# A change to a kernel

A Trainium2 kernel in raw Bass. Each change is traced through the code before it is run; then its result is given, and at the end why.

## The inputs

From the reference program:

~~~python
kernel_name = 'mk_xattn_ffn_d4_seqx_r8_f832e8'
~~~

The reference program's inputs, by name, type and shape:

~~~text
x: float32 [8, 256, 128]
ctx_768: float32 [8, 512, 96]
L0_xattn_Wq: float32 [128, 128]
L0_xattn_bq: float32 [128]
L0_xattn_Wk: float32 [96, 128]
L0_xattn_bk: float32 [128]
L0_xattn_Wv: float32 [96, 128]
L0_xattn_bv: float32 [128]
L0_xattn_Wo: float32 [128, 128]
L0_xattn_bo: float32 [128]
L0_xattn_ln_gamma: float32 [128]
L0_xattn_ln_beta: float32 [128]
L0_ffn_ln_g: float32 [128]
L0_ffn_ln_b: float32 [128]
L0_ffn_rW: float32 [128, 8]
L0_ffn_rb: float32 [8]
L0_ffn_W1: float32 [8, 128, 256]
L0_ffn_b1: float32 [8, 256]
L0_ffn_W2: float32 [8, 256, 128]
L0_ffn_b2: float32 [8, 128]
L1_xattn_W_d2v: float32 [128, 96]
L1_xattn_b_d2v: float32 [128]
L1_xattn_W_img: float32 [128, 128]
L1_xattn_b_img: float32 [128]
L1_xattn_W_txt: float32 [128, 128]
L1_xattn_b_txt: float32 [128]
L1_xattn_W_att0: float32 [64, 128]
L1_xattn_b_att0: float32 [64]
L1_xattn_W_att1: float32 [64, 128]
L1_xattn_b_att1: float32 [64]
L1_xattn_W_f1: float32 [512, 256]
L1_xattn_b_f1: float32 [512]
L1_xattn_W_f2: float32 [128, 512]
L1_xattn_b_f2: float32 [128]
L1_ffn_ln_g: float32 [128]
L1_ffn_ln_b: float32 [128]
L1_ffn_attn_w: float32 [128, 128]
L1_ffn_attn_b: float32 [128]
L1_ffn_gate_w: float32 [128, 8]
L1_ffn_w1: float32 [8, 128, 512]
L1_ffn_b1: float32 [8, 512]
L1_ffn_w2: float32 [8, 512, 128]
L1_ffn_b2: float32 [8, 128]
L1_ffn_next_w: float32 [128, 128]
L1_ffn_next_b: float32 [128]
L2_xattn_Wq: float32 [128, 512]
L2_xattn_Wk: float32 [96, 512]
L2_xattn_Wv: float32 [96, 512]
L2_xattn_Wo: float32 [512, 128]
L2_xattn_bo: float32 [128]
L2_ffn_W_Q: float32 [128, 128]
L2_ffn_W_K: float32 [128, 128]
L2_ffn_W_O: float32 [128, 128]
L2_ffn_W_inv: float32 [128, 128]
L2_ffn_V_fwd: float32 [8, 128, 64]
L2_ffn_W_fwd: float32 [8, 128, 64]
L2_ffn_U_fwd: float32 [8, 128, 64]
L2_ffn_b_fwd: float32 [8, 128]
L2_ffn_V_inv: float32 [8, 128, 64]
L2_ffn_W_inv_exp: float32 [8, 128, 64]
L2_ffn_U_inv: float32 [8, 128, 64]
L2_ffn_b_inv: float32 [8, 128]
L2_ffn_router_w1: float32 [128, 128]
L2_ffn_router_b1: float32 [128]
L2_ffn_router_w2: float32 [8, 128]
L2_ffn_router_b2: float32 [8]
L2_ffn_alpha_bi: float32 []
L2_ffn_expert_bias: float32 [8]
L3_xattn_Wq: float32 [128, 1024]
L3_xattn_Wk: float32 [96, 1024]
L3_xattn_Wv: float32 [96, 1024]
L3_xattn_Wo: float32 [1024, 128]
L3_xattn_bo: float32 [128]
L3_ffn_Wr: float32 [128, 8]
L3_ffn_br: float32 [8]
L3_ffn_W1: float32 [8, 128, 128]
L3_ffn_b1: float32 [8, 128]
L3_ffn_W2: float32 [8, 128, 128]
L3_ffn_b2: float32 [8, 128]
~~~

## The kernel

This version passes the check below. Parts that the changes do not touch are left out, as marked.

~~~python
from collections import namedtuple
from contextlib import ExitStack
import concourse.bass as bass
import numpy as np
from concourse import mybir
F32 = mybir.dt.float32
F32R = mybir.dt.float32r
BF16 = mybir.dt.bfloat16
I32 = mybir.dt.int32
ALU = mybir.AluOpType
ACT = mybir.ActivationFunctionType
AX = mybir.AxisListType
P = 128
B, T, D = 8, 256, 128
S, DC = 512, 96
N = B * T
TILES = N // P
TPB = T // P
KT = S // P
EPS = 1e-5
E = 8
MAGIC = 12582912.0
C_ID = 0
# ... lines 24 to 42 left out
    def __init__(self, engine, sem, per_turn=0):
        self.engine, self.sem, self.per_turn = engine, sem, per_turn
# ... lines 45 to 54 left out
class Scope:
    to_clear = []
    ended = []
    def __init__(self, nc, ctx, name):
        self.nc, self.ctx, self.name = nc, ctx, name
    def sb(self, name, shape, dtype=F32):
        return self.ctx.enter_context(self.nc.sbuf_tensor(f"{self.name}_{name}", shape, dtype))
    def ps(self, name, shape=(P, 512), dtype=F32):
        return self.ctx.enter_context(self.nc.psum_tensor(f"{self.name}_{name}_ps", list(shape), dtype))
    def sem(self, name):
        sem = self.ctx.enter_context(self.nc.semaphore(f"{self.name}_{name}"))
        Scope.to_clear.append(sem.num)
        return sem
    def sems(self, names):
        return namedtuple("Semaphores", names)(*[self.sem(n) for n in names])
    def block(self):
        return self.ctx.enter_context(self.nc.Block())
def end_stage():
    assert not set(Scope.to_clear) & set(Scope.ended)
    Scope.ended[:] = sorted(set(Scope.to_clear))
    Scope.to_clear.clear()
def clear_ended(e):
    runs = []
    for n in Scope.ended:
        if runs and runs[-1][1] == n:
            runs[-1][1] = n + 1
        else:
            runs.append([n, n + 1])
    for first, end in runs:
        e.sem_clear(range(first, end))
# ... lines 85 to 87 left out
def keep_busy(e, g, out, times):
    for _ in range(times):
        e.matmul(out[:, 0:P], g.ident, g.ident, start=True, stop=True)
# ... lines 91 to 137 left out
    def gpsimd(self, e, b):
        for n in range(self.norms):
            e.wait_ge(self.var_ready, self.norms * b + n + 1)
            e.tensor_tensor(self.rstd[:, :], self.var[:, :], self.g.neg_half[:, 0:self.tiles],
                            ALU.pow).then_inc(self.rstd_ready, 1)
# ... lines 143 to 147 left out
class Ahead:
# ... lines 149 to 182 left out
    def gpsimd(self, e, n):
        e.wait_ge(self.var_ready, n + 1)
        e.tensor_tensor(self.rstd[:, :], self.var[:, :], self.g.neg_half[:, 0:self.tiles], ALU.pow).then_inc(self.rstd_ready, 1)
# ... lines 186 to 206 left out
    def keep(self, e, n, out, src):
        e.wait_ge(self.z_turned, n + 1)
        e.activation(out, src, ACT.Copy).then_inc(self.z_kept, 1)
# ... lines 210 to 212 left out
class SplitWeights:
# ... lines 214 to 222 left out
    def scalar_high(self, e):
        e.wait_ge(self.loaded, 16 * len(self.names))
        for n in self.names:
            hi, lo = self.g.split[n]
            e.activation(hi[:, :], self.raw[n][:, :], ACT.Copy).then_inc(self.w_hi_ready, 1)
# ... lines 228 to 232 left out
    def low(self, e):
        for i, n in enumerate(self.names):
# ... lines 235 to 312 stand in the diff
    STEPS = GROUPS * KT
    STACK = 4 * D
# ... lines 315 to 320 stand in the diff
        cT = s.sb("cT", [DC + 1, S])
        k_square = s.sb("k_square", [P, KT, D])
# ... lines 323 to 351 left out
        sc = [s.ps(f"scores{i}", (P, 2 * 512)) for i in range(2)]
        pvps = [s.ps(f"pv{i}") for i in range(2)]
        work = [s.ps(f"work{i}") for i in range(2)]
        names = ["v_padded", "ident_ready", "slots_ready", "c_fixed", "zT_ready", "k_projected", "v_projected", "q_projected",
                 "k_kept", "v_kept", "qp_ready", "k_squared", "q_squared", "k_summed", "q_summed", "residual_next_ready", "residual_ready", "k_clamped", "q_clamped",
                 "k_scale_next", "k_scale_ready", "q_norm_ready", "k_hi_ready", "k_lo_ready", "qn_ready", "q_hi_ready",
                 "q_lo_ready", "k_turned", "q_turned", "kS_ready", "qS_ready", "v_low_ready",
# ... lines 359 to 369 stand in the diff
            return parts[:, :, first:first + step + 1:step, :]
# ... lines 371 to 376 stand in the diff
                turn(b)
            turn(B - 2)
            turn(B - 1)
        def parts(b):
            if isinstance(b, int):
                return b > 0, b + 1 < B, b + 2 < B
# ... lines 383 to 389 stand in the diff
            def keep_v(b, low):
                done = 12 if low else 16
# ... lines 392 to 394 left out
                rows = v_rows[:, :, :].rearrange("p t (h d) -> p t h d", d=HD)[:, :, h, :]
                ones = bcast(g.ones[:, 0:1].unsqueeze(2).unsqueeze(3), list(rows.shape))
                e.tensor_tensor(v[:, :, h, 0:HD], rows, ones, ALU.mult).then_inc(m.v_low_ready if low else m.v_high_ready, 1)
# ... lines 398 to 413 left out
            def keep_residual(b):
                wait(e, m.y_kept, b)
                e.wait_ge(m.residual_next_ready, b + 1)
                e.tensor_tensor(residual[:, :, :], residual_next[:, :, :],
                                bcast(g.ones[:, 0:1].unsqueeze(2), [P, TPB, D]), ALU.mult).then_inc(m.residual_ready, 1)
            def k_scales(b):
                e.wait_ge(m.k_clamped, b + 1)
                e.tensor_tensor(kscale_next[:, :], kclamped[:, :], g.neg_half[:, 0:KT], ALU.pow).then_inc(m.k_scale_next, 1)
            def q_norms(b):
                e.wait_ge(m.q_clamped, b + 1)
                e.tensor_tensor(qnorm[:, :], qclamped[:, :], g.neg_half[:, 0:TPB], ALU.pow).then_inc(m.q_norm_ready, 1)
            def finish(b):
                e.wait_ge(m.yvar_ready, b + 1)
                e.tensor_tensor(yrstd[:, :], yvar[:, :], g.neg_half[:, 0:TPB], ALU.pow).then_inc(m.yrstd_ready, 1)
# ... lines 428 to 436 left out
            def first_chunk():
# ... lines 438 to 440 left out
                e.tensor_tensor(f.rstd[:, :], f.var[:, :], g.neg_half[:, 0:2 * CT], ALU.pow).then_inc(m.first_rstd_ready, 1)
                e.wait_ge(m.first_rstd_ready, 1)
                e.tensor_tensor(f.base_scale[:, :], f.rstd[:, CT:2 * CT], g.ones[:, 0:CT], ALU.add).then_inc(m.first_base_ready, 1)
                e.tensor_tensor(f.base_shift[:, :], f.neg_mean[:, :], f.rstd[:, CT:2 * CT], ALU.mult).then_inc(m.first_base_ready, 1)
            def split_w1(first, end):
                f = g.l0_first
                e.wait_ge(g.weights_loaded, 16 * len(g.loads))
                for x in range(first, end):
                    e.tensor_copy(f.w1_hi[:, x, :], g.l0_w1[:, x, :]).then_inc(m.w1_hi_ready, 1)
                    e.wait_ge(m.w1_hi_ready, x + 1)
                    e.tensor_tensor(f.w1_lo[:, x, :], g.l0_w1[:, x, :], f.w1_hi[:, x, :], ALU.subtract).then_inc(m.w1_lo_ready, 1)
            def turn(b):
                before, after, after_that = parts(b)
# ... lines 454 to 465 left out
                if before:
# ... lines 467 to 473 left out
                    k_scales(b + 1)
                if after_that:
# ... lines 476 to 483 stand in the diff
            e.wait_ge(m.qn_ready, TPB)
            square_k(0)
            k_scales(0)
            e.memset(v[:, :, :, :], 0.0).then_inc(m.v_padded, 1)
            e.wait_ge(m.v_padded, 1)
# ... lines 489 to 494 stand in the diff
            turns(e, turn)
            finish(B - 1)
            update(B - 1)
            e.wait_ge(m.w1_lo_ready, E)
            e.wait_ge(m.x_updated, 3 * B)
        @block.tensor
        def _(e):
            last_item = [None, None]
            def bank(n, kind, b, i=0):
                before = last_item[n % 2]
# ... lines 505 to 510 stand in the diff
                            "q": ((m.qp_ready, c + 1),),
                            "k_turned": ((m.kS_ready, GROUPS * c + j + 1),),
                            "q_turned": ((m.qS_ready, 2 * c + j + 1),),
                            "pv": ((m.o_ready, GROUPS * c + j + 1),),
                            "o": ((m.oT_ready, c + 1),),
                            "out": ((m.y_kept, c + 1),)}[kept]:
# ... lines 517 to 522 stand in the diff
                if not isinstance(b, int) or b > 0:
                    e.wait_ge(m.c_fixed, b + 1)
                for t in range(KT):
                    last = e.matmul(w[:, t * P:(t + 1) * P], context[:, t * P:(t + 1) * P], g.l0_wk[:, :], start=True, stop=True)
                last.then_inc(m.k_projected, 1)
            def values(n, b):
                w = bank(n, "v", b)
# ... lines 530 to 532 left out
            def tokens(n, b):
                front.tensor(e, b, bank(n, "z", b))
# ... lines 535 to 556 left out
            def turn_pv(n, b, grp):
                w = bank(n, "pv", b, grp)
                e.wait_ge(m.pv_kept, GROUPS * b + grp + 1)
                for i in range(TPB):
                    last = e.transpose(w[:, i * P:(i + 1) * P], pv[:, i * P:(i + 1) * P], g.ident)
                last.then_inc(m.pv_turned, 1)
            def turn_o(n, b):
                w = bank(n, "o", b)
                e.wait_ge(m.o_ready, GROUPS * b + GROUPS)
                for i in range(TPB):
                    last = e.transpose(w[:, i * P:(i + 1) * P], o[:, i, :], g.ident)
                last.then_inc(m.o_turned, 1)
            def output(n, b):
                w = bank(n, "out", b)
                e.wait_ge(m.oT_ready, b + 1)
# ... lines 572 to 577 stand in the diff
                if t == 0:
                    e.wait_ge(m.kS_ready, GROUPS * b + grp + 1)
                    e.wait_ge(m.qS_ready, 2 * b + grp // 2 + 1)
                for half in range(2):
                    rows = slice(64 * half, 64 * half + 64)
                    last = e.matmul(sc[n % 2][:, half * 512:half * 512 + 512], kS[rows, grp, t * P:(t + 1) * P],
                                    qS[rows, grp, :, :], start=True, stop=True, tile_position=(64 * half, 0))
                last.then_inc(m.scores_ready, 1)
            def weighted(b, n):
# ... lines 587 to 594 left out
                for j in range(GH):
                    last = e.matmul(pvps[grp % 2][32 * j:32 * j + 32, 0:T], v[:, t, GH * grp + j, :],
# ... lines 597 to 599 left out
            def between(b, n):
                before, after, after_that = parts(b)
                if n == STEPS:
# ... lines 603 to 608 stand in the diff
                    queries(n, b + 1)
                if before and n == 3:
# ... lines 611 to 613 left out
                if before and n == 5:
                    output(n, b - 1)
                if n in (6, 9, 13):
                    turn_pv(n, b, (6, 9, 13).index(n))
                if after and n == 7:
                    values(n, b + 1)
                if after and n in (8, 11, 12, 15):
                    turn_keys(n, b + 1, (8, 11, 12, 15).index(n))
                if after and n in (10, 14):
                    turn_queries(n, b + 1, (10, 14).index(n))
            def turn(b):
                before, after, _ = parts(b)
                last_item[:] = [("z", b + 1, 0) if after else ("q_turned", b, 1), ("k_turned", b, 3)]
                for n in range(1, STEPS, 2):
# ... lines 628 to 632 left out
                    weighted(b, n - 1)
# ... lines 634 to 639 stand in the diff
            keep_busy(e, g, pvps[1], 2)
# ... lines 641 to 664 stand in the diff
            turn_o(3, B - 1)
            output(5, B - 1)
        @block.scalar
        def _(e):
            def keep_v(b, w):
                e.wait_ge(m.v_projected, b + 1)
                wait(e, m.v_high_ready, b)
                e.activation(v_rows[:, :, :], work[w][:, :].rearrange("p (t d) -> p t d", d=D), ACT.Copy).then_inc(m.v_kept, 1)
            def keep_z(b, w):
                e.wait_ge(front.z_turned, b + 1)
                e.activation(zT[:, :], work[w][:, 0:T], ACT.Copy).then_inc(m.zT_ready, 1)
# ... lines 676 to 681 stand in the diff
                e.activation(kscale[:, :], kscale_next[:, :], ACT.Copy).then_inc(m.k_scale_ready, 1)
            def exps(b, n):
# ... lines 684 to 687 left out
                e.activation(prob[n % 4][:, :], sc[n % 2][:, :], ACT.Exp, scale=kscale[:, n % KT:n % KT + 1]).then_inc(m.prob_ready, 1)
            def turn(b):
# ... lines 690 to 695 stand in the diff
                        keep_o(b - 1)
                    if n == 9 and after:
# ... lines 698 to 707 stand in the diff
        @block.vector
        def _(e):
            norm_steps = Steps(e, m.steps, front.steps)
            def norm_statistics(b):
                norm_steps.begin(b)
                for i in range(TPB):
                    norm_steps.add(e.bn_stats(front.stats[:, i, :], front.tile(b, i)))
                norm_steps.settle()
                e.memset(front.held[:, :], 0.0)
                for i in range(TPB):
                    norm_steps.add(e.bn_aggr(front.mv[:, i, :], front.stats[:, i, :]))
                norm_steps.settle()
                e.tensor_scalar(front.var[:, :], front.mv[:, :, 1], EPS, None, ALU.add).then_inc(front.var_ready, 1)
                norm_steps.end()
            def norm_apply(b):
                e.wait_ge(front.rstd_ready, b + 1)
                for i in range(TPB):
                    e.tensor_scalar(front.z[:, i, :], front.tile(b, i), front.mv[:, i, 0:1], front.rstd[:, i:i + 1],
                                    ALU.subtract, ALU.mult).then_inc(front.z_ready, 1)
# ... lines 727 to 739 left out
            def first_apply():
                f = g.l0_first
                e.wait_ge(m.first_rstd_ready, 1)
# ... lines 743 to 748 stand in the diff
                wait(e, m.k_lo_ready, b)
                e.tensor_copy(k_rows[:, :, :], work[0][:, :].rearrange("p (t d) -> p t d", d=D)).then_inc(m.k_kept, 1)
            def keep_q(b, w):
                e.wait_ge(m.q_projected, b + 1)
                wait(e, m.residual_next_ready, b)
                e.tensor_tensor(qp[:, :, :], work[w][:, 0:T].rearrange("p (i d) -> p i d", d=D),
# ... lines 755 to 759 left out
            def clamp_k(b):
                e.wait_ge(m.k_squared, b + 1)
                e.tensor_reduce(ksum[:, :], k_square[:, :, :], AX.X, ALU.add).then_inc(m.k_summed, 1)
# ... lines 763 to 765 left out
            def clamp_q(b):
                e.wait_ge(m.q_squared, b + 1)
                e.tensor_reduce(qsum[:, :], q_square[:, :, :], AX.X, ALU.add).then_inc(m.q_summed, 1)
# ... lines 769 to 783 left out
            def keep_kS(b, grp, w):
                e.wait_ge(m.k_turned, GROUPS * b + grp + 1)
                wait(e, m.scores_ready, STEPS * (b - 1) + 4 * grp + 4)
                e.tensor_copy(kS[:, grp, :], work[w][:, :].bitcast(F32R)).then_inc(m.kS_ready, 1)
            def keep_qS(b, i, w):
                e.wait_ge(m.q_turned, 2 * b + i + 1)
                wait(e, m.scores_ready, STEPS * (b - 1) + 8 * i + 8)
                turned = work[w][:, :].bitcast(F32R).rearrange("p (g q) -> p g q", q=T)
                e.tensor_tensor(qS[:, 2 * i:2 * i + 2, :, :], bcast(turned.unsqueeze(2), [P, 2, 2, T]),
                                bcast(own_slot[:, :].unsqueeze(1).unsqueeze(3), [P, 2, 2, T]), ALU.mult).then_inc(m.qS_ready, 1)
            def keep_pv(b, grp):
                e.wait_ge(m.pv_ready, STEPS * b + KT * (grp + 1))
                wait(e, m.pv_turned, GROUPS * b + grp)
                e.tensor_copy(pv[:, :], pvps[grp % 2][:, 0:T]).then_inc(m.pv_kept, 1)
# ... lines 798 to 807 left out
            def add_qp(b):
# ... lines 809 to 818 left out
                e.memset(front.held[:, :], 0.0)
# ... lines 820 to 827 left out
                                    ALU.subtract, ALU.mult).then_inc(m.y_ready, 1)
# ... lines 829 to 834 stand in the diff
                        keep_pv(b - 1, 3)
                    if n == 2 and before:
# ... lines 837 to 875 left out
                    if n == 15:
                        if not after:
                            first_apply()
                        if after:
# ... lines 880 to 892 stand in the diff
            clamp_q(0)
            e.wait_ge(g.x_loaded, 16)
# ... lines 895 to 901 left out
            keep_kS(0, 1, 0)
# ... lines 903 to 908 stand in the diff
            add_qp(B - 1)
            norm_y(B - 1)
class FirstChunk:
    TILES = 4
    def __init__(self, s):
        CT = self.TILES
# ... lines 915 to 935 left out
def l0_ffn(nc, g, a):
# ... lines 937 to 955 left out
    with ExitStack() as ctx:
        s = Scope(nc, ctx, "l0f")
        first = g.l0_first
# ... lines 959 to 984 left out
        part = s.sb("part", [P, 4])
# ... lines 986 to 1005 left out
        block = s.block()
        def filled(name):
# ... lines 1008 to 1013 left out
        def _(sp):
            for n in ("d2v", "img", "txt", "att0", "att1"):
                sp.dma_start(raw[n][:, :], a["L1_xattn_W_" + n]).then_inc(m.raw_loaded, 16)
            sp.dma_start(raw["f1"][:, :, :], a["L1_xattn_W_f1"].rearrange("(f p) i -> p f i", p=P)).then_inc(m.raw_loaded, 16)
            sp.dma_start(raw["f2"][:, :, :], a["L1_xattn_W_f2"].rearrange("o (f i) -> o f i", i=D)).then_inc(m.raw_loaded, 16)
        @block.gpsimd
        def _(e):
            clear_ended(e)
            def powers(c):
                e.wait_ge(m.var_ready, 2 * c)
                wait(e, m.base_ready, 2 * (c - 1))
                e.tensor_tensor(rstd[:, :], var[:, :], g.neg_half[:, 0:2 * CT], ALU.pow).then_inc(m.rstd_ready, 1)
            def base(c):
                e.wait_ge(m.rstd_ready, c)
                e.wait_ge(m.x_based, CT * c)
                e.tensor_tensor(base_scale[:, :], rstd[:, CT:2 * CT], g.ones[:, 0:CT], ALU.add).then_inc(m.base_ready, 1)
# ... lines 1030 to 1041 left out
            def next_powers(c):
                e.wait_ge(m.next_var_ready, c + 1)
                e.tensor_tensor(next_rstd[:, :], next_var[:, :], g.neg_half[:, 0:CT], ALU.pow).then_inc(m.next_rstd_ready, 1)
# ... lines 1045 to 1053 left out
        def _(e):
            TURNED = ("l2_projections", "l2_router", "l2_u0", "l2_u1", "l1_small", "f1_left", "f1_right", "f2")
            def chain_free(name):
                i = CHAIN.index(name)
                last = CHAIN[i - 1] if i else None
                if last in TURNED:
                    e.wait_ge(m.turned_kept, TURNED.index(last) + 1)
                elif last in ("ctx_turned", "vis_turned"):
                    e.wait_ge(m.top_found, 1 if last == "ctx_turned" else 2)
# ... lines 1063 to 1138 left out
            def turn_l2(name, first, count):
                chain_free(name)
                for i, (_, src) in enumerate(g.to_turn[first:first + count]):
                    rows, cols = src.shape
# ... lines 1143 to 1242 left out
        def _(e):
# ... lines 1244 to 1280 left out
            def keep_l2(name, first, count):
                e.wait_ge(m.chain_filled, filled(name))
                for i, (to, src) in enumerate(g.to_turn[first:first + count]):
                    rows, cols = src.shape
# ... lines 1285 to 1625 left out
        self.index = s.sb(f"{name}_index", [K, n] if n > 1 else [1, K], I32)
# ... lines 1627 to 1635 left out
        self.turned = s.sem(f"{name}_turned")
# ... lines 1637 to 1695 left out
class LastExperts:
# ... lines 1697 to 1710 left out
        self.first_loaded = [s.sem(f"first_loaded{b}") for b in range(B)]
# ... lines 1712 to 1714 left out
        at = (b % 2 * self.K + k) * D
# ... lines 1716 to 1718 left out
    def load(self, sp, b):
        choice, at = (self.early, b) if b < self.EARLY else (self.final, 0)
        first, second = self.a["L3_ffn_W1"], self.a["L3_ffn_W2"]
# ... lines 1722 to 1784 left out
def wide_attention(nc, g, name, HEADS, wq, wk, wv, wo, bo, last_tiles, last_tokens, a=None):
    HD = 64
# ... lines 1787 to 1792 left out
    with ExitStack() as scope:
# ... lines 1794 to 1814 left out
        work = [s.ps(f"work{i}") for i in range(2)]
# ... lines 1816 to 1819 left out
        block = s.block()
# ... lines 1821 to 1840 left out
        def late_rows():
            rows = tps[0][:, 0:len(last_tiles) * P]
            width = last_tokens(g.z_hi).shape
            return rows.rearrange("p (k r) -> p k r", k=width[1]) if len(width) == 3 else rows
        def bank(u):
            return sps[:, u * 512:(u + 1) * 512]
# ... lines 1847 to 1888 left out
            def _(sp):
                for b in range(B - 1):
                    experts.load(sp, b)
                for b in range(3):
                    experts.store(sp, b)
                experts.load(sp, B - 1)
                for b in range(3, B):
                    experts.store(sp, b)
                sp.wait_ge(experts.stored, 16 * B)
        @block.tensor
        def _(e):
# ... lines 1900 to 1931 left out
            def scores(b, c, halves=range(TPB)):
# ... lines 1933 to 1935 left out
                for i in halves:
                    queries = slice(i * P, (i + 1) * P)
                    wait(e, m.exp_ready, UNITS * (n - 1) + 2 * i + 2)
                    for k, (q, key) in enumerate(((q_hi, k_hi), (q_hi, k_lo), (q_lo, k_hi))):
                        for h in range(2):
                            rows = slice(HD * h, HD * h + HD)
# ... lines 1942 to 1944 left out
            def turned(b, c, u):
# ... lines 1946 to 2350 left out
def l1_ffn(nc, g, a):
# ... lines 2352 to 2357 left out
    W = MB * P
# ... lines 2359 to 2364 left out
    with ExitStack() as ctx:
# ... lines 2366 to 2370 left out
        sc = s.sb("out_scale", [P, 1])
# ... lines 2372 to 2385 left out
        unread = s.sb("unread", [P, 1])
        weights = SplitWeights(s, g, a, ("2q", "2k", "2v"))
        ahead = Ahead(s, g, NT)
        turn_ps, mix_ps = s.ps("turned"), s.ps("mixed")
# ... lines 2390 to 2399 left out
        block = s.block()
        def load(sp, u, j, first):
            src, dst, loaded = ((a["L1_ffn_w1"].rearrange("e d f -> d e f"), w1, w1_loaded) if first else
# ... lines 2403 to 2417 left out
        def _(sp):
            for j in range(PAIR):
                load(sp, 0, j, True)
                load(sp, 0, j, False)
            weights.sync(sp)
            for u in range(1, TURNS):
                for j in range(PAIR):
                    sp.wait_ge(m.h_ready, HB * (u - 1) + FT // 2 * (j + 1))
                    load(sp, u, j, True)
                for j in range(PAIR):
                    sp.wait_ge(m.y_ready, PAIR * (u - 1) + j + 1)
                    load(sp, u, j, False)
        @block.gpsimd
        def _(e):
            clear_ended(e)
            def power(u):
                for part in (1, 0):
                    cols = slice(NT * part, NT * (part + 1))
                    e.wait_ge(m.var_ready, 2 * u + 2 - part)
                    wait(e, m.inner_ready, NT * u)
                    e.tensor_tensor(rstd[:, cols], var[:, cols], g.neg_half[:, 0:NT], ALU.pow).then_inc(m.rstd_ready, 1)
            hb, xb = batch_of(1)
            e.tensor_scalar(hb, hb, inverse[:, HID:HID + 1], MAGIC, ALU.mult, ALU.add).then_inc(m.first_shifted, 1)
            power(0)
            power(1)
            power(2)
            power(3)
            ahead.gpsimd(e, 0)
            ahead.gpsimd(e, 1)
            ahead.gpsimd(e, 2)
# ... lines 2448 to 2689 left out
def l2_ffn(nc, g, a):
    C = 4
    CT = 4
    W = CT * P
    TURNS = TILES // CT
    ROWS = 64
    with ExitStack() as outer:
# ... lines 2697 to 2708 left out
        with ExitStack() as ctx:
            s = Scope(nc, ctx, "l2f_front")
            hT = [[s.sb(f"hT{r}{i}", [P, W]) for i in range(2)] for r in range(2)]
            ones = s.sb("ones", [P, T])
            ident = s.sb("ident", [P, P], F32R)
            zero = s.sb("zero", [P, D])
            PARTS = [(0, TILES - CT), (TILES - CT, TILES)]
# ... lines 2716 to 2739 left out
            def keep_weights(e, n, kept):
                e.wait_ge(m.w_turned, n + 1)
                dst, src = wT[:, n * W:(n + 1) * W], ring[place[n, "w"]][:, :].bitcast(F32R)
# ... lines 2743 to 2748 left out
            def _(sp):
                weights.sync(sp)
# ... lines 2751 to 2779 left out
            def _(e):
                used = [None] * len(ring)
                turn = 0
                def bank(sem, count):
                    nonlocal turn
                    i = turn % len(ring)
                    if used[i]:
                        e.wait_ge(*used[i])
                    used[i] = (sem, count)
                    turn += 1
                    return ring[i]
                def product(lhsT, rhs, kept, ready):
                    e.matmul(bank(*kept)[:, :], lhsT[:, :], rhs, start=True, stop=True).then_inc(ready, 1)
                def logits(c, r):
                    e.wait_ge(m.h_kept, 2 * c + r + 1)
                    part = c // (TURNS - 1)
# ... lines 2796 to 2836 left out
            def _(e):
                for step in range(1, TURNS + 2):
                    c = step - 1
                    if c == 1:
                        late.keep(e, 0, g.zT[:, N - T:N], zps[:, 0:T])
                    if 0 <= c < TURNS:
                        e.wait_ge(m.q_ready, c + 1)
                        e.activation(qT[0][:, c * W:(c + 1) * W], ring[place[c, "q"]][:, :], ACT.Copy).then_inc(m.q_kept, 1)
                    c = step - 2
                    if 0 <= c < TURNS:
                        e.wait_ge(m.iq_ready, c + 1)
                        e.activation(qT[1][:, c * W:(c + 1) * W], ring[place[c, "iq"]][:, :], ACT.Copy).then_inc(m.iq_kept, 1)
                        for r in range(2):
                            if c >= 2:
                                e.wait_ge(m.logits_ready, 2 * (c - 2) + r + 1)
                            e.wait_ge(m.h_ready, 2 * c + r + 1)
                            e.activation(hT[r][c % 2][:, :], ring[place[c, f"h{r}"]][:, :], ACT.Gelu,
                                         bias=g.l2_rb1[:, 0:1]).then_inc(m.h_kept, 1)
                for n, (lo, hi) in enumerate(PARTS):
                    e.wait_ge(m.shifted_ready, n + 1)
                    e.activation(ex[:, :, lo:hi, :], shifted[:, :, lo:hi, :], ACT.Exp).then_inc(m.ex_ready, 1)
                for n in range(0, TURNS, 2):
                    keep_weights(e, n, m.wT_kept_act)
                e.wait_ge(m.wT_kept_act, TURNS // 2)
# ... lines 2861 to 2948 left out
            ups = s.ps("update")
# ... lines 2950 to 2959 left out
            def _(e):
                def low_part(u, r, low, full, high):
                    e.wait_ge(m.hi_ready, 4 * u + 2 * r + 2)
                    e.tensor_tensor(low[r][:, :], full[r][:, u * W:(u + 1) * W], high[r][:, :], ALU.subtract).then_inc(m.lo_ready, 1)
                def product_low(k):
                    e.wait_ge(m.prod_hi_ready, k + 1)
                    wait(e, m.prod_used, k - 1)
                    e.tensor_tensor(prod_lo[k % 2][:, :], prod[k % 2][:, :], prod_hi[k % 2], ALU.subtract).then_inc(m.prod_lo_ready, 1)
                for u in range(TURNS):
                    for n in range(STEPS):
                        if n == 0:
                            low_part(u, 1, q_lo, qT, q_hi)
                        if n == 1:
                            low_part(u, 1, c_lo, cum, c_hi)
                        if n == 4 and u + 1 < TURNS:
                            low_part(u + 1, 0, q_lo, qT, q_hi)
                        if n == 5 and u + 1 < TURNS:
                            low_part(u + 1, 0, c_lo, cum, c_hi)
                        if n == 6 and u > 0:
                            ahead.gpsimd(e, u - 1)
                            ahead.shifts(e, u - 1)
                        product_low(STEPS * u + n)
# ... lines 2982 to 3113 left out
def l1_attention(nc, g, a):
    FT = 4
    INV_SQRT = 1.0 / np.sqrt(D)
    with ExitStack() as outer:
# ... lines 3118 to 3125 left out
        with ExitStack() as ctx:
# ... lines 3127 to 3136 left out
            sc = s.sb("out_scales", [P, 3])
# ... lines 3138 to 3145 left out
            unread = s.sb("unread", [P, 1])
# ... lines 3147 to 3163 left out
            def _(e):
# ... lines 3165 to 3201 left out
                def largest(n):
                    b, r = ORDER[n]
                    if r == 1:
                        e.wait_ge(m.f_updated, n + 1)
                        e.tensor_reduce(top[:, b:b + 1], zT[:, b * T:(b + 1) * T], AX.X, ALU.max,
                                        apply_absolute_value=True).then_inc(m.top_ready, 1)
# ... lines 3208 to 3329 left out
            def _(e):
# ... lines 3331 to 3360 left out
                def turned(n, k):
# ... lines 3362 to 3399 left out
        with ExitStack() as ctx:
# ... lines 3401 to 3403 left out
            PER = S // T
            part = s.sb("part", [P, 2])
            one_top = s.sb("one_top", [1, 2])
            one_step = s.sb("one_step", [1, 2])
            sc = s.sb("out_scale", [P, 1])
# ... lines 3409 to 3418 left out
            def _(e):
                for u in range(TILES // 4):
                    xs = g.x[:, 4 * u:4 * u + 4, :]
                    e.tensor_tensor(xs, xs, bcast(g.l1_bf2[:, :].unsqueeze(1), [P, 4, D]), ALU.add).then_inc(m.x_biased, 1)
                e.wait_ge(m.x_biased, TILES // 4)
            @block.scalar
            def _(e):
                def shifted(c):
                    wait(e, m.quantised, c - 1)
                    e.activation(shift[c % 2][:, :], zT[:, c * S:(c + 1) * S], ACT.Identity, scale=inverse[:, FUSED:FUSED + 1],
                                 bias=g.magic[:, :]).then_inc(m.shifted, 1)
                def keep_h(c, k):
                    e.wait_ge(m.h_ready, FT * c + k + 1)
                    e.activation(hid[:, k, c * S:(c + 1) * S], hps[(FT * c + k) % BANKS][:, :], ACT.Relu, scale=sc[:, :],
                                 bias=g.l1_bf1[:, k:k + 1]).then_inc(m.h_kept, 1)
                e.wait_ge(m.scale_ready, 2)
                shifted(0)
                e.activation(shift_a[:, :], avg[:, :], ACT.Identity, scale=inverse[:, FUSED:FUSED + 1], bias=g.magic[:, :]).then_inc(m.avg_shifted, 1)
                shifted(1)
                e.wait_ge(m.out_scale_ready, 1)
                for c in range(CHUNKS):
                    for k in range(FT):
                        keep_h(c, k)
                    if c + 2 < CHUNKS:
                        shifted(c + 2)
# ... lines 3444 to 3484 left out
            def _(e):
                def turn_part(i):
                    e.wait_ge(m.part_ready, i + 1)
                    wait(e, m.scale_ready, 2 * i)
                    e.transpose(chain[0:1, 0:P], part[:, i:i + 1], g.ident).then_inc(m.turned, 1)
                def spread(i):
                    e.wait_ge(m.step_ready, i + 1)
                    e.matmul(chain[:, 0:1], g.ones[0:1, 0:P], one_step[:, i:i + 1], start=True, stop=True).then_inc(m.spread, 1)
                def hidden(c, k):
                    n = FT * c + k
                    wait(e, m.h_kept, n - BANKS + 1)
                    features = slice(k * P, (k + 1) * P)
                    out = hps[n % BANKS][:, :]
                    e.matmul(out, q["f1"][:, 0, features], qx[c % 2][:, :], start=True, stop=False)
                    e.wait_ge(m.avg_quantised, 1)
                    e.matmul(out, q["f1"][:, 1, features], bcast(qa[:, PER * c:PER * (c + 1)].unsqueeze(2), [P, PER, T]),
                             start=False, stop=True).then_inc(m.h_ready, 1)
                turn_part(0)
                spread(0)
                for c in range(CHUNKS):
                    e.wait_ge(m.quantised, c + 1)
                    for k in range(FT):
                        hidden(c, k)
                turn_part(1)
                spread(1)
def load_weights(g, sp):
    for dst, src in g.loads:
        sp.dma_start(dst, src).then_inc(g.weights_loaded, 16)
STAGES = [l0_attention, l0_ffn, l1_attention, l1_ffn, l2_attention, l2_ffn, l3_attention]
def build(nc, a, stages=None):
    with ExitStack() as ctx, ExitStack() as for_l3, ExitStack() as for_l2, ExitStack() as for_arena, ExitStack() as for_l0, ExitStack() as for_turning, ExitStack() as for_l1, ExitStack() as for_wide, ExitStack() as for_zT:
# ... lines 3516 to 3518 left out
        def keep(name, shape, dtype=F32):
            return life[-1].enter_context(nc.sbuf_tensor(name, shape, dtype))
        def loaded(name, shape, src, where=None):
# ... lines 3522 to 3524 left out
        g.loads_first, g.loads_late, g.loads_vectors, g.loads, g.to_turn = [], [], [], [], []
# ... lines 3526 to 3528 left out
        g.ctxT = keep("ctxT", [DC + 1, B * S])
        g.ones = keep("ones", [P, P])
        g.ctx_tops = keep("ctx_tops", [DC, B])
        g.neg_half = keep("neg_half", [P, TILES])
        g.magic = keep("magic", [P, 1])
        g.ident = g.const[:, C_ID:C_ID + P]
        g.vector_rows = keep("vector_rows", [P, P])
        g.vectors = keep("vectors", [P, P])
        g.vectors_used = 0
        g.x_loaded = ctx.enter_context(nc.semaphore("x_loaded"))
        g.late_loaded = ctx.enter_context(nc.semaphore("late_loaded"))
        g.vectors_loaded = ctx.enter_context(nc.semaphore("vectors_loaded"))
        g.weights_loaded = ctx.enter_context(nc.semaphore("weights_loaded"))
        def row(v):
            return a[v].unsqueeze(0)
        def rows(v):
# ... lines 3545 to 3552 left out
        def transposed(name, w):
            rows, cols = a[w].shape
# ... lines 3555 to 3623 left out
        g.arena = keep("arena", [P, 2 * B * S])
# ... lines 3625 to 3644 left out
        g.l0_first = FirstChunk(Scope(nc, for_l0, "l0f"))
        life.append(for_turning)
        for name, shape, src, moves in raws:
            raw = loaded(name + "_raw", shape, src)
            for dst, part in moves:
                g.to_turn.append((dst, part(raw)))
        def shared_by_wide_layers(life):
            def take(name, shape, dtype):
                return life.enter_context(nc.sbuf_tensor(name, shape, dtype))
            g.z_hi, g.z_lo = take("z_hi", [P, N], F32R), take("z_lo", [P, N], F32R)
            g.split = {}
            for l, heads in (("2", 8), ("3", 16)):
# ... lines 3657 to 3664 stand in the diff
            if stage in (l2_attention, l3_attention):
                for_zT.close()
                g.zT = for_zT.enter_context(nc.sbuf_tensor("zT_of_" + stage.__name__, [P, N], F32))
            if stages is None or stage in stages:
                stage(nc, g, a)
                end_stage()
            if stage is l0_attention:
                g.l1 = L1Tiles(Scope(nc, for_l1, "l1"), g)
# ... lines 3673 to 3678 left out
            def _(e):
                clear_ended(e)
# ... lines 3681 to 3693 left out
~~~

## The check

Each version is built for the chip and then run in the instruction-level simulator with its race detector on. The run must end, and the outputs must be finite and agree with the reference within bounds. A version can fail by a data race, a semaphore race, a deadlock, NaN or inf, wrong values, a read of memory that it has not written, or a refusal by the build. The simulator fills memory that was never written with NaN and refuses most reads of bytes that still belong to an earlier tile. The race detector takes semaphore waits and drains, with what follows from them, as order. Queue order serves between TensorE's matmuls and transposes, except in the row-tile case below; on another engine it does not order a compute instruction's write after an earlier compute instruction's read, whatever the distance. It also counts as data races, when nothing orders them, two engines on one PSUM bank and 32-partition quadrant, reads included; two matmuls from different row tiles of one tiling mode into one bank and quadrant; and two Pool instructions in which different Q7 cores both read or both write the same 16 partitions, the cores being counted from each operand's start partition. A wait on an engine's compute instruction covers its earlier compute instructions. Most reads of SBUF or PSUM bytes last written under another tensor's name are refused, padding included.

## Change 1, to the kernel above

~~~diff
--- before.py
+++ after.py
@@ -235,78 +235,6 @@
             hi, lo = self.g.split[n]
             e.wait_ge(self.w_hi_ready, i + 1)
             e.tensor_tensor(lo[:, :], self.raw[n][:, :], hi[:, :], ALU.subtract).then_inc(self.w_lo_ready, 1)
-def load_stage(nc, g, a):
-    with ExitStack() as ctx:
-        s = Scope(nc, ctx, "load")
-        rows = s.sb("ctx_rows", [P, B * KT, DC])
-        turned = [s.ps(f"turned{i}") for i in range(2)]
-        ident_loaded = s.sem("ident_loaded")
-        PARTS = 4
-        PER = B // PARTS
-        BY_ACT = len(g.loads_vectors) // 2
-        unread = s.sb("unread", [P, 1])
-        ctx_loaded = [s.sem(f"ctx_loaded{part}") for part in range(PARTS)]
-        table_loaded = s.sem("table_loaded")
-        first_loaded = s.sem("first_loaded")
-        ctx_turned = s.sem("ctx_turned")
-        ctx_kept = s.sem("ctx_kept")
-        filled = s.sem("filled")
-        ctx_measured = s.sem("ctx_measured")
-        block = s.block()
-        @block.sync
-        def _(sp):
-            x_src = a["x"].rearrange("b (i p) d -> p (b i) d", p=P)
-            sp.dma_start(g.ident, a["constants"][:, C_ID:C_ID + P]).then_inc(ident_loaded, 16)
-            for part in range(PARTS):
-                sp.dma_start(rows[:, KT * PER * part:KT * PER * (part + 1), :].rearrange("p (b t) d -> p b (t d)", t=KT),
-                             a["ctx_768"][PER * part:PER * (part + 1)].rearrange("b (p t) d -> p b (t d)", t=KT)).then_inc(ctx_loaded[part], 16)
-                if part == 0:
-                    sp.dma_start(g.x[:, 0:TPB, :], x_src[:, 0:TPB, :]).then_inc(first_loaded, 16)
-            for dst, src in g.loads_first:
-                sp.dma_start(dst, src).then_inc(first_loaded, 16)
-            sp.dma_start(g.x[:, TPB:TILES, :], x_src[:, TPB:TILES, :]).then_inc(g.x_loaded, 16)
-            for dst, src in g.loads_late:
-                sp.dma_start(dst, src).then_inc(g.late_loaded, 16)
-            for dst, src in g.loads_vectors[BY_ACT:]:
-                sp.dma_start(dst, src).then_inc(g.vectors_loaded, 16)
-            sp.wait_ge(first_loaded, 16 * (1 + len(g.loads_first)))
-        @block.gpsimd
-        def _(e):
-            e.memset(g.neg_half[:, :], -0.5).then_inc(filled, 1)
-            e.memset(g.ones[:, :], 1.0).then_inc(filled, 1)
-            e.memset(g.magic[:, :], MAGIC).then_inc(filled, 1)
-            e.wait_ge(filled, 3)
-            e.memset(g.ctxT[DC:DC + 1, :], 1.0).then_inc(filled, 1)
-            e.wait_ge(filled, 4)
-        @block.tensor
-        def _(e):
-            e.wait_ge(ident_loaded, 16)
-            keep_busy(e, g, turned[1], 5)
-            for b in range(B):
-                if b % PER == 0:
-                    e.wait_ge(ctx_loaded[b // PER], 16)
-                if b >= 2:
-                    e.wait_ge(ctx_kept, b - 1)
-                for t in range(KT):
-                    last = e.transpose(turned[b % 2][0:DC, t * P:(t + 1) * P], rows[:, KT * b + t, :], g.ident)
-                last.then_inc(ctx_turned, 1)
-        @block.vector
-        def _(e):
-            for b in range(B):
-                e.wait_ge(ctx_kept, b + 1)
-                e.tensor_reduce(g.ctx_tops[:, b:b + 1], g.ctxT[0:DC, b * S:(b + 1) * S], AX.X, ALU.max,
-                                apply_absolute_value=True).then_inc(ctx_measured, 1)
-            e.wait_ge(ctx_measured, B)
-        @block.scalar
-        def _(e):
-            for dst, src in g.loads_vectors[:BY_ACT]:
-                e.dma_start(dst, src).then_inc(g.vectors_loaded, 16)
-            e.wait_ge(filled, 1)
-            e.activation(unread[:, :], g.neg_half[:, 0:1], ACT.Copy).then_inc(table_loaded, 1)
-            for b in range(B):
-                e.wait_ge(ctx_turned, b + 1)
-                e.activation(g.ctxT[0:DC, b * S:(b + 1) * S], turned[b % 2][0:DC, :], ACT.Copy).then_inc(ctx_kept, 1)
-            e.wait_ge(ctx_kept, B)
 def l0_attention(nc, g, a):
     HEADS, HD = 16, 8
     GROUPS, GH = 4, 4
@@ -315,6 +243,13 @@
     with ExitStack() as ctx:
         s = Scope(nc, ctx, "l0a")
         front = Front(s, g)
+        PARTS = 4
+        PER = B // PARTS
+        TOPS_AT = (0, 1, 2, 6, 8, 10, 13, 14)
+        BY_ACT = len(g.loads_first) - 2
+        ctx_rows = g.arena[:, 0:B * KT * DC].rearrange("p (t d) -> p t d", d=DC)
+        unread = s.sb("unread", [P, 1])
+        ctx_loaded = [s.sem(f"ctx_loaded{part}") for part in range(PARTS)]
         ident = s.sb("ident", [P, P], F32R)
         own_slot = s.sb("own_slot", [P, 2])
         zT = s.sb("zT", [P, T])
@@ -359,11 +294,29 @@
                  "v_high_ready", "scores_ready", "prob_ready", "pv_ready", "pv_kept", "pv_turned", "rsum_ready",
                  "o_ready", "o_turned", "oT_ready", "out_ready", "y_kept", "y_stats", "yvar_ready", "yrstd_ready", "y_ready",
                  "x_updated", "steps", "first_stats", "first_var_ready", "first_rstd_ready", "first_base_ready", "first_z_ready",
-                 "w1_hi_ready", "w1_lo_ready", "vectors_turned", "vectors_kept"]
+                 "w1_hi_ready", "w1_lo_ready", "vectors_turned", "vectors_kept",
+                 "ident_loaded", "x_first_loaded", "first_loaded", "table_loaded", "filled", "ctx_turned", "ctx_kept", "ctx_measured"]
         m = s.sems(names)
         block = s.block()
         @block.sync
         def _(sp):
+            x_src = a["x"].rearrange("b (i p) d -> p (b i) d", p=P)
+            def context(part):
+                sp.dma_start(ctx_rows[:, KT * PER * part:KT * PER * (part + 1), :].rearrange("p (b t) d -> p b (t d)", t=KT),
+                             a["ctx_768"][PER * part:PER * (part + 1)].rearrange("b (p t) d -> p b (t d)", t=KT)).then_inc(ctx_loaded[part], 16)
+            sp.dma_start(g.ident, a["constants"][:, C_ID:C_ID + P]).then_inc(m.ident_loaded, 16)
+            sp.dma_start(g.x[:, 0:TPB, :], x_src[:, 0:TPB, :]).then_inc(m.x_first_loaded, 16)
+            context(0)
+            for dst, src in g.loads_first[BY_ACT:]:
+                sp.dma_start(dst, src).then_inc(m.first_loaded, 16)
+            context(1)
+            sp.dma_start(g.x[:, TPB:TILES, :], x_src[:, TPB:TILES, :]).then_inc(g.x_loaded, 16)
+            context(2)
+            context(3)
+            for dst, src in g.loads_late:
+                sp.dma_start(dst, src).then_inc(g.late_loaded, 16)
+            for dst, src in g.loads_vectors:
+                sp.dma_start(dst, src).then_inc(g.vectors_loaded, 16)
             load_weights(g, sp)
         def stacked(ap, first, step):
             parts = ap.rearrange("p t (h k d) -> p (t h) k d", k=4, d=HD)
@@ -371,6 +324,9 @@
         def repeated(ap):
             x = ap.rearrange("p t (h d) -> p (t h) d", d=HD)
             return bcast(x.unsqueeze(2), [P, x.shape[1], 2, HD])
+        def context_bank(b):
+            first = S * (b % 2)
+            return sc[b // 2 % 2][:, first:first + S]
         def turns(e, turn):
             turn(0)
             with e.Fori(1, B - 2) as b:
@@ -383,7 +339,12 @@
             return True, True, True
         @block.gpsimd
         def _(e):
-            clear_ended(e)
+            e.memset(g.neg_half[:, :], -0.5).then_inc(m.filled, 1)
+            e.memset(g.ones[:, :], 1.0).then_inc(m.filled, 1)
+            e.memset(g.magic[:, :], MAGIC).then_inc(m.filled, 1)
+            e.wait_ge(m.filled, 3)
+            e.memset(g.ctxT[DC:DC + 1, :], 1.0).then_inc(m.filled, 1)
+            e.wait_ge(m.filled, 4)
             def fix_c(b):
                 wait(e, m.v_projected, b)
                 e.tensor_copy(cT[:, :], g.ctxT[:, bass.ds(b * S, S)]).then_inc(m.c_fixed, 1)
@@ -476,8 +437,9 @@
                     front.gpsimd(e, b + 2)
                 if after:
                     keep_v(b + 1, True)
+            front.gpsimd(e, 0)
+            e.wait_ge(m.ctx_kept, 1)
             fix_c(0)
-            front.gpsimd(e, 0)
             k_low(0)
             q_norms(0)
             front.gpsimd(e, 1)
@@ -489,6 +451,7 @@
             e.memset(v[:, :, :, HD:HD + 1], 1.0).then_inc(m.v_padded, 1)
             e.wait_ge(g.late_loaded, 16 * len(g.loads_late))
             next_residual(0)
+            e.wait_ge(m.ctx_kept, B)
             fix_c(1)
             keep_v(0, True)
             keep_v(0, False)
@@ -505,6 +468,7 @@
                 if before is not None:
                     kept, c, j = before
                     for sem, count in {
+                            "vectors": ((m.vectors_kept, 1),),
                             "k": ((m.k_kept, c + 1),),
                             "v": ((m.v_kept, c + 1),),
                             "z": ((m.zT_ready, c + 1),),
@@ -517,6 +481,14 @@
                         e.wait_ge(sem, count)
                 last_item[n % 2] = (kind, b, i)
                 return work[n % 2]
+            def turn_context(b):
+                if b % PER == 0:
+                    e.wait_ge(ctx_loaded[b // PER], 16)
+                if b >= 4:
+                    e.wait_ge(m.ctx_kept, b - 3)
+                for t in range(KT):
+                    last = e.transpose(context_bank(b)[0:DC, t * P:(t + 1) * P], ctx_rows[:, KT * b + t, :], g.ident)
+                last.then_inc(m.ctx_turned, 1)
             def keys(n, b):
                 w = bank(n, "k", b)
                 context = g.ctxT[:, 0:S] if isinstance(b, int) and b == 0 else cT[:, :]
@@ -572,6 +544,11 @@
                 for i in range(TPB):
                     last = e.matmul(w[:, i * P:(i + 1) * P], oT[:, i * P:(i + 1) * P], g.l0_wo[:, :], start=True, stop=True)
                 last.then_inc(m.out_ready, 1)
+            def turn_vectors(n):
+                w = bank(n, "vectors", 0)
+                e.wait_ge(g.vectors_loaded, 16 * len(g.loads_vectors))
+                e.transpose(w[:, 0:g.vectors_used], g.vector_rows[0:g.vectors_used, :],
+                            g.ident[0:g.vectors_used, 0:g.vectors_used]).then_inc(m.vectors_turned, 1)
             def scores(b, n):
                 grp, t = divmod(n, KT)
                 wait(e, m.prob_ready, STEPS * b + n - 1)
@@ -603,6 +580,8 @@
                     if after_that:
                         tokens(n, b + 2)
                     return
+                if not before and n == 1:
+                    turn_vectors(n)
                 if before and n == 1:
                     turn_pv(n, b - 1, 3)
                 if after and n == 2:
@@ -634,6 +613,13 @@
                     weighted(b, n)
                     between(b, n)
                     between(b, n + 1)
+            e.wait_ge(m.ident_loaded, 16)
+            keep_busy(e, g, pvps[1], 5)
+            turn_context(0)
+            turn_context(1)
+            e.wait_ge(m.first_loaded, 16 * len(g.loads_first))
+            e.wait_ge(m.filled, 4)
+            e.wait_ge(m.ctx_kept, 1)
             keys(0, 0)
             keep_busy(e, g, pvps[1], 2)
             tokens(1, 0)
@@ -641,24 +627,24 @@
             queries(2, 0)
             e.wait_ge(m.c_fixed, 1)
             values(3, 0)
-            keep_busy(e, g, pvps[1], 6)
-            e.wait_ge(g.vectors_loaded, 16 * len(g.loads_vectors))
-            e.transpose(pvps[0][:, 0:g.vectors_used], g.vector_rows[0:g.vectors_used, :],
-                        g.ident[0:g.vectors_used, 0:g.vectors_used]).then_inc(m.vectors_turned, 1)
+            for b in range(2, 6):
+                turn_context(b)
             e.wait_ge(m.ident_ready, 1)
             turn_keys(4, 0, 0)
-            keep_busy(e, g, pvps[1], 7)
+            turn_context(6)
+            turn_context(7)
+            keep_busy(e, g, pvps[1], 4)
             turn_queries(5, 0, 0)
             turn_keys(6, 0, 1)
             keep_busy(e, g, pvps[1], 4)
             turn_keys(7, 0, 2)
+            e.wait_ge(m.ctx_kept, B)
             scores(0, 0)
             scores(0, 1)
             turn_queries(8, 0, 1)
             turn_keys(9, 0, 3)
             tokens(10, 1)
             e.wait_ge(m.v_padded, 2)
-            e.wait_ge(m.vectors_kept, 1)
             e.wait_ge(g.late_loaded, 16 * len(g.loads_late))
             turns(e, turn)
             turn_pv(1, B - 1, 3)
@@ -676,6 +662,12 @@
             def keep_o(b):
                 e.wait_ge(m.o_turned, b + 1)
                 e.activation(oT[:, :], work[1][:, 0:T], ACT.Copy).then_inc(m.oT_ready, 1)
+            def keep_context(b):
+                e.wait_ge(m.ctx_turned, b + 1)
+                e.activation(g.ctxT[0:DC, b * S:(b + 1) * S], context_bank(b)[0:DC, :], ACT.Copy).then_inc(m.ctx_kept, 1)
+            def keep_vectors():
+                e.wait_ge(m.vectors_turned, 1)
+                e.activation(g.vectors[:, 0:g.vectors_used], work[1][:, 0:g.vectors_used], ACT.Copy).then_inc(m.vectors_kept, 1)
             def take_scales(b):
                 wait(e, m.prob_ready, STEPS * b)
                 e.wait_ge(m.k_scale_next, b + 1)
@@ -690,6 +682,8 @@
                 before, after, _ = parts(b)
                 for n in range(STEPS):
                     exps(b, n)
+                    if n == 2 and not before:
+                        keep_vectors()
                     if n == 1 and after:
                         keep_z(b + 1, 0)
                     if n == 5 and before:
@@ -698,10 +692,16 @@
                         keep_v(b + 1, 1)
                     if n == 15 and after:
                         take_scales(b + 1)
+            for dst, src in g.loads_first[:BY_ACT]:
+                e.dma_start(dst, src).then_inc(m.first_loaded, 16)
+            e.wait_ge(m.filled, 1)
+            e.activation(unread[:, :], g.neg_half[:, 0:1], ACT.Copy).then_inc(m.table_loaded, 1)
+            keep_context(0)
+            keep_context(1)
             keep_z(0, 1)
             keep_v(0, 1)
-            e.wait_ge(m.vectors_turned, 1)
-            e.activation(g.vectors[:, 0:g.vectors_used], pvps[0][:, 0:g.vectors_used], ACT.Copy).then_inc(m.vectors_kept, 1)
+            for b in range(2, B):
+                keep_context(b)
             take_scales(0)
             turns(e, turn)
             keep_o(B - 1)
@@ -743,6 +743,9 @@
                 for t in range(f.TILES):
                     e.tensor_scalar(f.z[:, t, :], g.x[:, t, :], f.mv[:, t, 0:1], f.rstd[:, t:t + 1], ALU.subtract,
                                     ALU.mult).then_inc(m.first_z_ready, 1)
+            def context_top(b):
+                e.tensor_reduce(g.ctx_tops[:, b:b + 1], g.ctxT[0:DC, b * S:(b + 1) * S], AX.X, ALU.max,
+                                apply_absolute_value=True).then_inc(m.ctx_measured, 1)
             def keep_k(b):
                 e.wait_ge(m.k_projected, b + 1)
                 wait(e, m.k_squared, b)
@@ -829,6 +832,8 @@
             def turn(b):
                 before, after, after_that = parts(b)
                 for n in range(STEPS):
+                    if n in TOPS_AT and not before:
+                        context_top(TOPS_AT.index(n))
                     if n == 0 and before:
                         keep_kS(b, 3, 1)
                     if n == 1 and before:
@@ -880,13 +885,16 @@
                             keep_qS(b + 1, 1, 0)
                         if after_that:
                             norm_apply(b + 2)
+            e.wait_ge(m.x_first_loaded, 16)
             norm_statistics(0)
+            e.wait_ge(m.ident_loaded, 16)
             e.tensor_copy(ident[:, :], g.ident).then_inc(m.ident_ready, 1)
             norm_apply(0)
             keep_k(0)
             k_high(0)
             e.tensor_reduce(own_slot[:, :], g.ident.rearrange("p (a s d) -> p s a d", s=2, d=32), AX.XY,
                             ALU.add).then_inc(m.slots_ready, 1)
+            e.wait_ge(m.first_loaded, 16 * len(g.loads_first))
             keep_q(0, 0)
             e.wait_ge(m.qp_ready, 1)
             e.tensor_tensor(q_square[:, :, :], qp[:, :, :], qp[:, :, :], ALU.mult).then_inc(m.q_squared, 1)
@@ -903,6 +911,7 @@
             keep_kS(0, 2, 1)
             keep_qS(0, 1, 0)
             keep_kS(0, 3, 1)
+            e.wait_ge(m.ctx_kept, B)
             turns(e, turn)
             keep_pv(B - 1, 3)
             divide(B - 1, 3, 1)
@@ -3657,8 +3666,6 @@
                 for n, rows in (("q", D), ("k", DC), ("v", DC)):
                     g.split[l + n] = [take(f"l{l}_w{n}_{part}", [rows, heads * 64], F32R) for part in ("hi", "lo")]
         Scope.ended.clear()
-        load_stage(nc, g, a)
-        end_stage()
         for stage in STAGES:
             if stage is l1_ffn:
                 shared_by_wide_layers(for_wide)
~~~

### Trace

1. Hunks in order.
- `load_stage` and its two calls go, with its block, its semaphores and the `rows`/`turned` tiles.
- `l0_attention` gains `ctx_rows`, a view of `g.arena` columns 0:3072 (8·4·96 of 8192), plus `unread`, four `ctx_loaded` and eight names in `m`.
- The sync queue issues ident, x, context, `loads_first`, late and vector DMAs before `load_weights`.
- `context_bank(b)` is a 512-column half of `sc[b // 2 % 2]`.
- Pool: `clear_ended` goes, four memsets arrive, `front.gpsimd(e, 0)` moves ahead of `fix_c(0)`, and two `ctx_kept` waits are added.
- PE: `turn_context`, `turn_vectors` (now in `work[1]`) and a "vectors" entry in `bank`.
- ACT: DMAs, the table warm-up, `keep_context`, and `keep_vectors` at n == 2 of turn 0.
- Vector: `context_top` at eight steps of turn 0, and new load waits.

2. Clearing. Is `clear_ended(e)` missed? `Scope.ended.clear()` runs just before the stages, so at the first stage the list is empty and the call would emit nothing. The first `end_stage` then compares `to_clear` with an empty `ended`, and its assert holds.

3. Waits that left with `load_stage`. Its end ordered ident, x tiles 0–1, `loads_first`, fills, `ctxT` and `ctx_tops` ahead of the stage. Each needs a new order.
- ident: PE has `e.wait_ge(m.ident_loaded, 16)` before its first matmul. Vector has it before the copy to `ident`, and `own_slot` comes later on Vector.
- x tiles 0–1: Vector waits `x_first_loaded` before `norm_statistics(0)`. Pool's later x work comes after `front.gpsimd(e, 0)`, which waits `var_ready >= 1`, signalled by Vector after that wait. `norm_statistics(1)` stands behind the existing `e.wait_ge(g.x_loaded, 16)` or later, as far as the lines print.
- `loads_first`: two queues increment `first_loaded`, len−2 from ACT and 2 from sync. PE and Vector wait only for 16·len, so no partial sum can satisfy either wait. PE waits before `keys(0, 0)`, Vector before `keep_q(0, 0)`. Pool's `k_low(0)` depends on the key path, hence on PE's wait.

4. Fills. The warm-up reads `neg_half` after `filled >= 1`; the neg_half memset is the first increment, and all four come from Pool. Pool waits for 3, writes `ctxT[96:97]`, then waits for 4 before `pow` or `tensor_copy` reads anything. PE waits for 4 before `keys` reads the 97-row slice. The ones row and ACT's rows 0:96 are disjoint.

5. `ctxT` readers. `keys(0, 0)` and `fix_c(0)` need batch 0: both follow `ctx_kept >= 1`. `fix_c(1)` and later follow Pool's `e.wait_ge(m.ctx_kept, B)`. `context_top` lies in Vector's turn 0, after Vector's own `ctx_kept` B wait. Nothing waits on `ctx_measured`; is `ctx_tops` unordered for later stages? Pool ends on `x_updated` 3·B, whose updates follow Vector's later y work, and a wait on a Vector instruction covers earlier ones. That orders the reductions for Pool, and the stage's end orders them ahead of the later stages.

6. PSUM halves. `sc[i]` is 1024 fp32, 4 KiB, two banks; sc, pv and work total 4+2+2 = 8 banks. By hand: b=0 sc0 low, 1 sc0 high, 2 sc1 low, 3 sc1 high, 4 sc0 low, 5 sc0 high, 6 sc1 low, 7 sc1 high. Reuse distance is 4. `e.wait_ge(m.ctx_kept, b - 3)` gives 1, 2, 3, 4 for b = 4..7, exactly the ACT read of the same bank. Neighbouring batches use different banks, so ACT reading half 0 while PE writes half 1 does not collide under the bank rule of the Trainium skill (PSUM). PE waits `ctx_kept` B before `scores(0, 0)`, so the 64-row tiles of `scores` enter banks whose transposes have already been read.

7. Is there a cycle in the prologue? PE: contexts 0, 1; ACT keeps 0, 1; PE `keys`, `tokens`, `queries`. `tokens(1, 0)` needs z: Vector `norm_apply(0)` needs `rstd_ready`, from Pool's `front.gpsimd(e, 0)`, which now precedes `fix_c(0)` and needs only `var_ready`. ACT `keep_z(0, 1)` frees `work[1]`. `values(3, 0)` needs `c_fixed` 1, which needs `ctx_kept` 1 and, ahead of it on Pool, `front.gpsimd(e, 0)`. ACT `keep_v(0, 1)` follows, then contexts 2..7.
PE contexts 2..5 need counts of at most 2, already reached. `turn_keys(4, 0, 0)` needs `qp_ready` for its bank and key parts from Vector and Pool `k_low(0)`; none waits on `ctx_kept` B. Context 6 needs 3, context 7 needs 4, supplied by ACT, which by then waits only on PE. Pool's and Vector's B waits come after the work feeding those transposes. `take_scales(0)` follows context 7 on ACT, while `k_scales(0)` on Pool needs nothing from it. No cycle shows.

8. `turn_vectors`. Does it overwrite `work[1]` early? Turn 0 sets `last_item[1] = ("k_turned", 0, 3)`, so bank(1) waits `kS_ready >= 4`, Vector's read by `keep_kS(0, 3, 1)`. It then records "vectors". The next printed odd user in turn 0 is `values(7, 1)`, n = 3 and 5 being `before` cases; its `bank` waits `vectors_kept >= 1`.
ACT reaches `keep_vectors` after exps 0, 1, 2. PE reaches `between(0, 1)` needing probabilities up to step 1, not 3, so neither blocks the other. `not before` is true only for b = 0: the Fori value gives True and B−1 gives True. Later turns reset `last_item`.

9. The dropped PE wait on `vectors_kept` before turns guarded `pvps[0]`, which vectors no longer use. `keep_busy` writes `pvps[1]`, ordered with `weighted` by the PE queue. Both use the full 128-row contraction.

10. Arena. Could another writer touch columns 0:3072 during these DMAs and transposes? Whether anything in `g.loads`, `loads_late` or the stage lies there is in left-out lines. The reading name is `arena`, written by its own DMAs, one `ctx_loaded` semaphore per part, with PE waiting at b = 0, 2, 4, 6. The rearrange merges t and d, contiguous at 96 elements, so shapes agree.

11. Operands: fp32 transposes to PSUM, ACT reads of PSUM into SBUF, and HWDGE DMAs from SP and ACT are all legal. SBUF grows by one small tile. `TOPS_AT` has eight distinct steps below 16, so every `ctx_tops` column is written once.

12. Weighing: no printed line yields a fault. The riskiest new access is the loan of score banks to the context transposes, closed by `e.wait_ge(m.ctx_kept, b - 3)` and the later `ctx_kept` B wait before `scores(0, 0)`. The remaining doubt is the arena's unseen users. The forecast is a pass.

Verdict before the run: it passes the check (chance of passing: 80 in 100).

### Result

The version passed the check. It also gave the right result on a Trainium2 chip.

## Why change 1 passed

A near version failed with a data race:

~~~text
RaceCondition: Serialization hazard (Pool instruction with Q7 core 6 writing SBUF partitions 96-111 then Pool instruction with Q7 core 0 writing SBUF partitions 96-111): the earlier instruction is Pool instruction #7 and engine Pool is only synchronized with Pool instructions through #4 when the current instruction issues; two Q7 cores both reading, or both writing, the same 16 SBUF partitions at the same time can corrupt data and hang the Pool engine (seen on trn2 hardware). Make the Pool engine wait for the earlier instruction's completion before it issues the current one.
Earlier instruction:
[cut]
~~~

From that version to this one:

~~~diff
--- before.py
+++ after.py
@@ -343,4 +343,5 @@
             e.memset(g.ones[:, :], 1.0).then_inc(m.filled, 1)
             e.memset(g.magic[:, :], MAGIC).then_inc(m.filled, 1)
+            e.wait_ge(m.filled, 3)
             e.memset(g.ctxT[DC:DC + 1, :], 1.0).then_inc(m.filled, 1)
             e.wait_ge(m.filled, 4)
~~~

The easiest place to break is the moved fill sequence on Pool. The first three memsets cover all 128 partitions, counted from start 0, so core 6 writes partitions 96–111. The fourth, `e.memset(g.ctxT[DC:DC + 1, :], 1.0)`, starts at `DC` = 96. Cores are counted from an operand's start partition, so core 0 writes there. Two different cores then write the same 16-partition group, though the tensors differ and no byte is shared.

`e.wait_ge(m.filled, 3)` closes this: all three wide memsets have completed before the fourth issues. The Trainium skill (GPSIMD Engine Reference) says that consecutive Pool instructions are not a barrier between the cores. The pair rule comes from the check's description and the message.

The near version lacks only that wait. Its message names core 6, then core 0, both writing 96–111, with Pool synchronized only through #4 while the earlier instruction is #7. The later one is the `ctxT` memset: the added wait stands directly before it, and `e.wait_ge(m.filled, 4)` directly after it orders all later Pool work. The earlier one is a wide memset, by its place probably `e.memset(g.magic[:, :], MAGIC)`; the message as shown is cut before it describes that instruction. The removed `load_stage` held the same guard, `e.wait_ge(filled, 3)`, so the move carried it over.

The trace in hindsight. Step 4 touches the deciding line, "Pool waits for 3, writes `ctxT[96:97]`", but gives no reason for it: it never counts Q7 cores from partition 96 against those of the wide memsets, so the main Pool risk went unargued. Step 12 instead names the score-bank loan as riskiest; its counts in step 6 recompute correctly (1, 2, 3, 4 for batches 4 to 7, and 4+2+2 banks).

Step 10 left the arena's other users open because those lines are not printed; the pass shows no conflict that the check detects, and the chip result was right. The deadlock and vector-bank questions of steps 7 and 8, partly resting on left-out lines, are settled the same way for this check.

To carry over. When fills move between Pool blocks, check each pair of Pool instructions by cores counted from each operand's start partition, and keep a completion wait between a full-height write and one that starts at a later partition such as 96.
